# A change to a kernel

A Trainium2 kernel in Tile for eight cores. Each change is traced through the code before it is run; then its result is given, and at the end why.

## The inputs

From the reference program:

~~~python
kernel_name = 'mk_prb_d2_jaxref_r8_5742ad'
~~~

The reference program's inputs, by name, type and shape, before any split over the cores:

~~~text
L0_attn_X: bfloat16 [2, 1024, 512]
L0_attn_Wq: bfloat16 [512, 512]
L0_attn_Wk: bfloat16 [512, 128]
L0_attn_Wv: bfloat16 [512, 128]
L0_attn_Wo: bfloat16 [512, 512]
L0_ffn_W: bfloat16 [512, 512]
L0_ffn_bias: bfloat16 [512]
L0_ffn_A: bfloat16 [16, 16, 512]
L0_ffn_Bf: bfloat16 [16, 512, 16]
L0_ffn_coeffs: bfloat16 [16]
L0_ffn_scales: bfloat16 [16]
L1_attn_bv_q: bfloat16 [4, 128]
L1_attn_bv_k: bfloat16 [4, 128]
L1_attn_bv_v: bfloat16 [4, 128]
L1_ffn_router_w: bfloat16 [512, 16]
L1_ffn_router_b: bfloat16 [16]
L1_ffn_router_bias: bfloat16 [16]
L1_ffn_ew1: bfloat16 [16, 512, 128]
L1_ffn_eb1: bfloat16 [16, 128]
L1_ffn_ew2: bfloat16 [16, 512, 128]
L1_ffn_eb2: bfloat16 [16, 128]
L1_ffn_ew3: bfloat16 [16, 128, 512]
L1_ffn_eb3: bfloat16 [16, 512]
L1_ffn_sw1: bfloat16 [512, 256]
L1_ffn_sb1: bfloat16 [256]
L1_ffn_sw2: bfloat16 [512, 256]
L1_ffn_sb2: bfloat16 [256]
L1_ffn_sw3: bfloat16 [256, 512]
L1_ffn_sb3: bfloat16 [512]
~~~

## The kernel

This version passes the check below. Parts that the changes do not touch are left out, as marked.

~~~python
from contextlib import ExitStack
import ml_dtypes
import numpy as np
import concourse.bass as bass
from concourse import mybir
F32 = mybir.dt.float32
BF16 = mybir.dt.bfloat16
I32 = mybir.dt.int32
ALU = mybir.AluOpType
ACTF = mybir.ActivationFunctionType
AX = mybir.AxisListType
GROUPS = [list(range(8))]
NEG = -1.0e30
SHIFT = 300.0
def input_shard_spec():
    eight = ("core_a", "core_b", "hbm")
    return {"L0_ffn_W": (eight, None), "L0_ffn_Bf": (None, eight, None)}
def _tables():
    j = np.arange(64)
    inv = 1.0 / 10000.0 ** (np.arange(8, dtype=np.float32) / 8)
    rope = np.zeros((8, 2, 128, 32), np.float32)
    small = np.zeros((8, 2, 128, 16), np.float32)
    diag = np.zeros((8, 128, 32), np.float32)
    p = np.arange(128)
    for r in range(8):
        for g in range(2):
# ... lines 27 to 33 left out
            key = np.tile(np.arange(8), 2)
# ... lines 35 to 42 left out
    ident = np.eye(128, dtype=np.float32)
# ... lines 44 to 60 left out
def kernel(tc, ins, outs):
# ... lines 62 to 66 left out
    ET = mybir.EngineType
    with ExitStack() as ctx:
        cst = ctx.enter_context(tc.tile_pool(name="cst", bufs=1))
        wk = ctx.enter_context(tc.tile_pool(name="wk", bufs=2))
        pp = ctx.enter_context(tc.tile_pool(name="pp", bufs=6))
        psS = ctx.enter_context(tc.tile_pool(name="psS", bufs=2, space=bass.MemoryType.PSUM))
        psM = ctx.enter_context(tc.tile_pool(name="psM", bufs=2, space=bass.MemoryType.PSUM))
        psO = ctx.enter_context(tc.tile_pool(name="psO", bufs=1, space=bass.MemoryType.PSUM))
        psY = ctx.enter_context(tc.tile_pool(name="psY", bufs=1, space=bass.MemoryType.PSUM))
        ctx.enter_context(tc.manual_schedule(engines={ET.PE, ET.DVE, ET.Activation, ET.SP, ET.Pool}))
        pid = nc.sync.partition_id()
        def sb(shape, dt, name, tag=None, bufs=1):
            return cst.tile(shape, dt, name=name, tag=tag or name, bufs=bufs)
        early = tc.tile_pool(name="early", bufs=1)
        ea = early.__enter__()
        late = []
        def eb(shape, dt, name, tag=None, bufs=1):
            return ea.tile(shape, dt, name=name, tag=tag or name, bufs=bufs)
        def lb(shape, dt, name, tag=None, bufs=1):
            if not late:
                early.__exit__(None, None, None)
                late.append(ctx.enter_context(tc.tile_pool(name="late", bufs=1, reuse_waits="tile")))
            return late[0].tile(shape, dt, name=name, tag=tag or name, bufs=bufs)
        def mtile(shape, dt):
            return psM.tile(shape, dt, name="m", tag="m")
        heavy = []
        def load(out_ap, in_ap, depth=None):
            ins_ = sp.dma_start(out=out_ap, in_=in_ap)
            if depth:
                if len(heavy) >= depth:
                    tc.add_manual_dep(
                        ins_.ins, heavy[-depth].ins.name,
                        mybir.DependencyInfo(mybir.DependencyClass.Sync, mybir.DependencyReason.DATA), reason="queue depth")
                heavy.append(ins_)
            return ins_
        xq = [eb([128, 512], BF16, f"xq{g}") for g in range(2)]
        xr = ins["L0_attn_X"][:, :, :].rearrange("b (i r) d -> r b i d", r=8)
        ident = sb([128, 128], BF16, "ident")
        wkv = eb([128, 2, 4, 128], BF16, "wkv")
        rope = eb([128, 64], F32, "rope")
        wq = eb([128, 4, 512], BF16, "wq")
        maskb = sb([128, 64], BF16, "maskb")
        def load_x(g):
            for b in range(2):
                sp.dma_start(
                    out=xq[g][64 * b : 64 * b + 64, :], in_=xr[bass.ds(pid, 1), b, 64 * g : 64 * g + 64, :].rearrange("o i d -> (o i) d"))
        act.dma_start(out=ident[:], in_=ident_t[:, :])
        load_x(0)
        act.dma_start(out=wkv[:, 0], in_=ins["L0_attn_Wk"][:, :].rearrange("(p k) n -> p k n", k=4))
        act.dma_start(out=wkv[:, 1], in_=ins["L0_attn_Wv"][:, :].rearrange("(p k) n -> p k n", k=4))
        load_x(1)
        sp.dma_start(out=rope[:], in_=rope_t[bass.ds(pid, 1), :, :].rearrange("o p f -> (o p) f"))
        sp.dma_start(out=maskb[:], in_=mask_t[bass.ds(pid, 1), :, :].rearrange("o p f -> (o p) f"))
        sp.dma_start(out=wq[:], in_=ins["L0_attn_Wq"][:, :].rearrange("(p k) n -> p k n", k=4))
        qs = [eb([128, 2, 4, 4, 32], BF16, f"qs{g}") for g in range(2)]
        ks = [eb([128, 8, 32], BF16, f"ks{g}") for g in range(2)]
        vp = [sb([128, 2, 4, 8, 32], BF16, f"vp{g}") for g in range(2)]
# ... lines 124 to 130 left out
        def clear_kq(g):
            dve.memset(ks[g][:], 0.0)
            dve.memset(ks[g][:, :, 16:17], 1.0)
            dve.memset(qs[g][:], 0.0)
        def clear_v(g):
            dve.memset(vp[g][:], 0.0)
            dve.memset(vp[g][:, :, :, :, 16:17], 1.0)
        def clear_rest():
            dve.memset(ones[:], 1.0)
            for g in range(2):
                dve.memset(gm[g][:], -3.0e38)
                dve.memset(gt[g][:], 0.0)
                dve.memset(gt[g][:, 16:17], 1.0)
            dve.memset(btile[:], 0.0)
            dve.memset(b3[:], 0.0)
        clear_kq(0)
        wp = psS.tile([128, 2, 512], F32, name="S", tag="S")
        wv = qs[0][:].rearrange("p h g s d -> p (h g s d)")
        for i in range(16):
            pe.matmul(wp[:, i % 2, :], wv[:, 0:128], wv[:, 0:512], start=True, stop=True, skip_group_check=True)
        clear_v(0)
        clear_kq(1)
        xn = [eb([128, 512], BF16, f"xn{g}") for g in range(2)]
        xnT = [eb([128, 4, 128], BF16, f"xnT{g}") for g in range(2)]
        vown = [eb([128, 128], BF16, f"vown{g}") for g in range(2)]
        kown = [eb([128, 2, 128], BF16, f"kown{g}") for g in range(2)]
        kg = [eb([128, 8, 2, 128], BF16, f"kg{g}") for g in range(2)]
        vg = [eb([128, 8, 128], BF16, f"vg{g}") for g in range(2)]
        kr = [sb([128, 2, 2, 4, 8, 16], BF16, f"kr{g}") for g in range(2)]
        qT0 = [eb([128, 2, 4, 128], BF16, f"qT0{g}") for g in range(2)]
        qT = [sb([128, 2, 4, 128], BF16, f"qT{g}") for g in range(2)]
        cmax = [eb([128, 4, 8], F32, f"cmax{g}") for g in range(2)]
        xF = [sb([128, 512], F32, f"xF{g}") for g in range(2)]
        x1 = [sb([128, 512], F32, f"x1{g}") for g in range(2)]
        def ln_stats(x_ap, name):
            st = wk.tile([128, 6], F32, name=name + "_st")
            dve.bn_stats(out=st[:], in_=x_ap)
            mv = wk.tile([128, 2], F32, name=name + "_mv")
            dve.bn_aggr(out=mv[:], in_=st[:])
            ve = wk.tile([128, 1], F32, name=name + "_ve")
            dve.tensor_scalar(out=ve[:], in0=mv[:, 1:2], scalar1=1e-5, scalar2=None, op0=ALU.add)
            rs = wk.tile([128, 1], F32, name=name + "_rs")
            pool.tensor_tensor(out=rs[:], in0=ve[:], in1=nhalf[:], op=ALU.pow)
            return mv, rs
        def ln_apply(x_ap, out_ap, mv, rs):
            dve.tensor_scalar(out=out_ap, in0=x_ap, scalar1=mv[:, 0:1], scalar2=rs[:], op0=ALU.subtract, op1=ALU.mult)
        def xn_transpose(g):
            tp = mtile([128, 4, 128], BF16)
            xv = xn[g][:].rearrange("p (c k) -> p k c", k=4)
            for c in range(4):
                pe.transpose(tp[:, c, :], xv[:, c, :], ident[:])
            act.copy(out=xnT[g][:], in_=tp[:])
        def do_rope(src, n, g, outs4, name):
            cosA = rope[:, 32 * g : 32 * g + 16]
            sinA = rope[:, 32 * g + 16 : 32 * g + 32]
            t1 = ea.tile([128, n, 16], F32, name=name + "_t1", tag="rt1", bufs=2)
            t2 = ea.tile([128, n, 16], F32, name=name + "_t2", tag="rt2", bufs=2)
            s3 = src.rearrange("p (h d) -> p h d", d=16)
            dve.tensor_tensor(out=t1[:], in0=s3, in1=cosA.unsqueeze(1).to_broadcast([128, n, 16]), op=ALU.mult)
            dve.tensor_tensor(out=t2[:, :, 0:8], in0=s3[:, :, 8:16], in1=sinA[:, 0:8].unsqueeze(1).to_broadcast([128, n, 8]), op=ALU.mult)
            dve.tensor_tensor(out=t2[:, :, 8:16], in0=s3[:, :, 0:8], in1=sinA[:, 8:16].unsqueeze(1).to_broadcast([128, n, 8]), op=ALU.mult)
            outs4(t1, t2)
        def kv_proj(g):
            kv = mtile([128, 2, 128], F32)
            for n in range(2):
                for c in range(4):
                    pe.matmul(kv[:, n, :], xnT[g][:, c, :], wkv[:, n, c, :], start=(c == 0), stop=(c == 3))
            act.copy(out=vown[g][:], in_=kv[:, 1, :])
            return kv
        def k_rope(g, kv):
            def fin(t1, t2):
                dve.tensor_tensor(out=ks[g][:, :, 0:16], in0=t1[:], in1=t2[:], op=ALU.add)
            do_rope(kv[:, 0, :], 8, g, fin, "rk")
        def k_transpose(g):
            tp = mtile([128, 2, 128], BF16)
            for h in range(2):
                pe.transpose(tp[:, h, :], ks[g][:, 4 * h : 4 * h + 4, :].rearrange("p k d -> p (k d)"), ident[:])
            act.copy(out=kown[g][:], in_=tp[:])
        def kv_gather(g):
            with tc.collective(replica_groups=GROUPS, shared_outs=[kg[g][:], vg[g][:]], sems=2) as cc:
                i1 = cc.remote_dma_broadcast_einops(
                    kg[g][:].rearrange("p r h i -> p r (h i)"), kown[g][:].rearrange("p h i -> p (h i)"),
                    remote_sem=cc.sems[0], repeat="R p f -> S p R f")
                i2 = cc.remote_dma_broadcast_einops(
                    vg[g][:], vown[g][:], remote_sem=cc.sems[1], repeat="R (k r) f -> S (R r) k f", sizes={"r": 16})
                cc.wait_inc(cc.sems[0], i1, acquire=[kg[g][:]])
                cc.wait_inc(cc.sems[1], i2, acquire=[vg[g][:]])
        def k_unpack(g, b):
            for h in range(2):
                dve.tensor_copy(
                    out=kr[g][:, b, h].rearrange("p k r i -> p r k i"),
                    in_=kg[g][:, :, h, 64 * b : 64 * b + 64].rearrange("p r (k i) -> p r k i", k=4))
        def v_unpack(g):
            dve.tensor_copy(
                out=vp[g][:, :, :, :, 0:16].rearrange("p b k h d -> p (b k) h d"),
                in_=vg[g][:].rearrange("p k (h d) -> p k h d", d=16))
        def q_transpose(g, dst, h, eng):
            tp = mtile([128, 4, 128], BF16)
            for gg in range(4):
                pe.transpose(tp[:, gg, :], qs[g][:, h, gg, :, :].rearrange("p s d -> p (s d)"), ident[:])
            if eng is act:
                act.copy(out=dst[:, h], in_=tp[:])
            else:
                dve.tensor_copy(out=dst[:, h], in_=tp[:])
        def q_proj(g):
            qp = mtile([128, 512], F32)
            for c in range(4):
                pe.matmul(qp[:], xnT[g][:, c, :], wq[:, c, :], start=(c == 0), stop=(c == 3))
            return qp
        def q_rope(g, qp):
            def fin(t1, t2):
                for h in range(2):
                    o4 = qs[g][:, h, :, :, 0:16].rearrange("p g s d -> p s g d")
                    a4 = t1[:, 16 * h : 16 * h + 16, :].rearrange("p (s g) d -> p s g d", s=4)
                    b4 = t2[:, 16 * h : 16 * h + 16, :].rearrange("p (s g) d -> p s g d", s=4)
                    dve.tensor_tensor(out=o4, in0=a4, in1=b4, op=ALU.add)
            do_rope(qp[:], 32, g, fin, "rq")
        def shift_scores(g, sp2):
            S = psS.tile([128, 2, 512], F32, name="S", tag="S")
            for s2 in range(2):
                s = 2 * sp2 + s2
                for hg in range(8):
                    h, gg = hg // 4, hg % 4
                    pe.matmul(
                        S[:, s2, hg * 16 : hg * 16 + 16].rearrange("p (b r) -> p b r", b=2), qT0[g][32 * s : 32 * s + 32, h, gg, :],
                        kg[0][32 * s : 32 * s + 32, :, h, :].rearrange("p r (b i) -> p b r i", b=2)[:, :, :, 0],
                        start=(hg == 0), stop=False, skip_group_check=True)
                pe.matmul(
                    S[:, s2, 0:128].rearrange("p (a k) -> p a k", a=8), ident[:],
                    maskb[:, 16 * g : 16 * g + 16].unsqueeze(1).to_broadcast([128, 8, 16]),
                    start=False, stop=True, skip_group_check=True)
            return S
        def shift_max(g, sp2, S):
            dve.tensor_reduce(
                out=cmax[g][:, 2 * sp2 : 2 * sp2 + 2, :], in_=S[:, :, 0:128].rearrange("p s (a k) -> p s a k", a=8),
                axis=AX.X, op=ALU.max)
        def shift_write(g):
            dve.tensor_scalar(
                out=qs[g][:].rearrange("p h g s d -> p (h g) s d")[:, :, :, 16],
                in0=cmax[g][:].rearrange("p s a -> p a s"), scalar1=SHIFT, scalar2=-1.0, op0=ALU.add, op1=ALU.mult)
        ws = eb([64, 512], BF16, "ws")
        load(ws[:], ins["L0_ffn_W"][:, :])
        bfs = eb([64, 16, 16], BF16, "bfs")
        load(bfs[:], ins["L0_ffn_Bf"][:, :, :].rearrange("e o r -> o e r"))
        amat = eb([128, 2, 512], BF16, "amat")
        load(amat[:], ins["L0_ffn_A"][:, :, :].rearrange("(c e) r d -> (e r) c d", c=2))
        er = eb([16, 256], F32, "er")
        load(er[:], er_t[:, :])
        cw = eb([16, 2], BF16, "cw")
        load(cw[:, 0:1], ins["L0_ffn_coeffs"][:].unsqueeze(1))
        load(cw[:, 1:2], ins["L0_ffn_scales"][:].unsqueeze(1))
        biasB = eb([128, 512], BF16, "biasB")
        load(biasB[:], ins["L0_ffn_bias"][:].partition_broadcast(128))
# ... lines 284 to 286 left out
        bft = eb([128, 2, 64], BF16, "bft")
        def ffn_a():
            cwf = eb([16, 1], F32, "cwf")
            dve.tensor_tensor(out=cwf[:], in0=cw[:, 0:1], in1=cw[:, 1:2], op=ALU.mult)
            wps = mtile([128, 2], F32)
            for c in range(2):
                pe.matmul(wps[:, c : c + 1], er[:, c * 128 : (c + 1) * 128], cwf[:], start=True, stop=True)
            dve.tensor_copy(out=wer[:], in_=wps[:])
        def ffn_b():
            tpb = mtile([128, 2, 64], BF16)
            for c in range(2):
                pe.transpose(tpb[:, c, :], bfs[:, 8 * c : 8 * c + 8, :].rearrange("o e r -> o (e r)"), ident[0:64, 0:64])
            for c in range(2):
                dve.tensor_scalar(out=bft[:, c, :], in0=tpb[:, c, :], scalar1=wer[:, c : c + 1], scalar2=None, op0=ALU.mult)
        def ffn_c():
            wf = mtile([128, 4, 64], F32)
            av = amat[:].rearrange("p c (f k) -> p c k f", k=4)
            wv = ws[:].rearrange("p (f k) -> p k f", k=4)
            for d in range(4):
                for c in range(2):
                    pe.matmul(wf[:, d, :], av[:, c, d, :], bft[:, c, :], start=(c == 0), stop=False)
                pe.matmul(wf[:, d, :], wv[:, d, :], ident[0:64, 0:64], start=False, stop=True)
            dve.tensor_copy(out=wfo[:], in_=wf[:])
            with tc.collective(replica_groups=GROUPS, shared_outs=[wfg[:]], sems=1) as cc:
                i1 = cc.remote_dma_broadcast_einops(
                    wfg[:].rearrange("p r d o -> p r (d o)"), wfo[:].rearrange("p d o -> p (d o)"),
                    remote_sem=cc.sems[0], repeat="R p f -> S p R f")
                cc.wait_inc(cc.sems[0], i1, acquire=[wfg[:]])
        def ffn_x(g):
            fp = mtile([128, 512], F32)
            for c in range(4):
                pe.matmul(fp[:].rearrange("p (r o) -> p r o", r=8), xnT[g][:, c, :], wfg[:, :, c, :], start=(c == 0), stop=(c == 3))
            dve.tensor_tensor(out=xF[g][:], in0=fp[:], in1=xF[g][:], op=ALU.add)
        mv0, rs0 = ln_stats(xq[0][:], "ln0")
        mv1, rs1 = ln_stats(xq[1][:], "ln0")
        ln_apply(xq[0][:], xn[0][:], mv0, rs0)
        xn_transpose(0)
        ln_apply(xq[1][:], xn[1][:], mv1, rs1)
        kv0 = kv_proj(0)
        k_rope(0, kv0)
        xn_transpose(1)
        k_transpose(0)
        kv_gather(0)
        clear_rest()
        kv1 = kv_proj(1)
        k_rope(1, kv1)
        qp0 = q_proj(0)
        k_transpose(1)
        q_rope(0, qp0)
        kv_gather(1)
        qp1 = q_proj(1)
        q_transpose(0, qT0[0], 0, act)
        q_transpose(0, qT0[0], 1, act)
        ffn_a()
        k_unpack(0, 0)
        S0 = shift_scores(0, 0)
        S1 = shift_scores(0, 1)
        shift_max(0, 0, S0)
        ffn_b()
        shift_max(0, 1, S1)
        shift_write(0)
        k_unpack(0, 1)
        q_transpose(0, qT[0], 0, act)
        q_transpose(0, qT[0], 1, act)
        v_unpack(0)
        clear_v(1)
        for g in range(2):
            pool.tensor_tensor(out=xF[g][:], in0=xq[g][:], in1=biasB[:], op=ALU.add)
        gate_u = eb([1, 16], BF16, "gate_u")
        sp.dma_start(out=gate_u[:], in_=kg[1][0:1, 7, 0, 0:16])
        D = 4
        wo = sb([128, 4, 512], BF16, "wo")
        load(wo[:], ins["L0_attn_Wo"][:, :].rearrange("(k p) n -> p k n", p=128), D)
        bvB = eb([128, 512], BF16, "bvB")
        load(bvB[:], ins["L1_attn_bv_v"][:, :].rearrange("h d -> (h d)").partition_broadcast(128), D)
# ... lines 362 to 373 left out
        for n, (ebn, sbn) in enumerate((("L1_ffn_eb1", "L1_ffn_sb1"), ("L1_ffn_eb2", "L1_ffn_sb2"))):
            load(btile[n : n + 1, 0:16, :], ins[ebn][:, :].unsqueeze(0), D)
            load(btile[n : n + 1, 16:18, :], ins[sbn][:].rearrange("(o t i) -> o t i", o=1, t=2), D)
        load(b3[0:16, :], ins["L1_ffn_eb3"][:, :], D)
        load(b3[16:17, :], ins["L1_ffn_sb3"][:].unsqueeze(0), D)
        sw12 = sb([128, 2, 4, 256], BF16, "sw12")
        for n, nm in enumerate(("sw1", "sw2")):
            load(sw12[:, n], ins["L1_ffn_" + nm][:, :].rearrange("(p k) i -> p k i", k=4), D)
        sw3 = sb([128, 2, 512], BF16, "sw3")
        load(sw3[:], ins["L1_ffn_sw3"][:, :].rearrange("(e i) o -> i e o", e=2), D)
        w12 = sb([128, 16, 2, 4, 128], BF16, "w12")
        w3 = sb([128, 16, 512], BF16, "w3")
# ... lines 386 to 392 left out
        qk = sb([128, 4], F32, "qk")
        def bind_a():
            ab = eb([128, 12], BF16, "ab")
            dve.scalar_tensor_tensor(
                out=ab[:], in0=bvT[:].rearrange("p n h -> p (n h)"), scalar=-1.0, in1=bvT[:].rearrange("p n h -> p (n h)"), op0=ALU.mult, op1=ALU.max)
            onesq = eb([128, 128], BF16, "onesq")
            dve.memset(onesq[:], 1.0)
            ap_ = mtile([128, 12], F32)
            pe.matmul(ap_[:], onesq[:], ab[:], start=True, stop=True)
            dve.tensor_copy(out=al[:].rearrange("p n h -> p (n h)"), in_=ap_[:])
            sg = eb([128, 2, 4], F32, "sg")
            dve.tensor_scalar(out=sg[:], in0=bvT[:, 0:2, :], scalar1=0.0, scalar2=2.0, op0=ALU.is_ge, op1=ALU.mult)
            dve.tensor_scalar(out=sg[:], in0=sg[:], scalar1=-1.0, scalar2=None, op0=ALU.add)
            qk2 = eb([128, 4], F32, "qk2")
            cst_scale = float(128.0**-0.5 * 4.0 * 0.5 / (128.0 * 128.0))
            dve.tensor_tensor(out=qk[:], in0=sg[:, 0, :], in1=sg[:, 1, :], op=ALU.mult)
            dve.tensor_tensor(out=qk2[:], in0=al[:, 0, :], in1=al[:, 1, :], op=ALU.mult)
            dve.scalar_tensor_tensor(out=qk[:], in0=qk[:], scalar=cst_scale, in1=qk2[:], op0=ALU.mult, op1=ALU.mult)
        def bind_b():
            sgv = eb([128, 512], F32, "sgv")
            dve.tensor_scalar(out=sgv[:], in0=bvB[:], scalar1=0.0, scalar2=2.0, op0=ALU.is_ge, op1=ALU.mult)
            alv = eb([128, 4], F32, "alv")
            dve.tensor_scalar(out=alv[:], in0=al[:, 2, :], scalar1=0.5 / 128.0, scalar2=None, op0=ALU.mult)
            dve.scalar_tensor_tensor(
                out=vbB[:], in0=sgv[:].rearrange("p (h d) -> p h d", h=4), scalar=-1.0,
                in1=alv[:].unsqueeze(2).to_broadcast([128, 4, 128]), op0=ALU.add, op1=ALU.mult)
            dve.tensor_scalar(out=sw3[:], in0=sw3[:], scalar1=0.5, scalar2=None, op0=ALU.mult)
        mD = maskb[:, 32:48]
        m01 = maskb[:, 48:64]
        Ot = {}
        Pt = {}
        Pl = {}
        oT = {}
        def q0w(G, k):
            q0 = 16 * (k - 4 * G) if k >= 4 * G else 0
            return q0, 64 - q0
        def offsets(u):
            offs = [0]
            for b, h, k in u["items"]:
                offs.append(offs[-1] + 4 * q0w(u["G"], k)[1])
            return offs
        def unit_s(u):
            G, sp2 = u["G"], u["sp2"]
            offs = offsets(u)
            S = psS.tile([128, 2, 512], F32, name="S", tag="S")
            for n, (b, h, k) in enumerate(u["items"]):
                q0, w = q0w(G, k)
                for s2 in range(2):
                    s = 2 * sp2 + s2
                    pe.matmul(
                        S[:, s2, offs[n] : offs[n + 1]].rearrange("p (g w) -> p g w", g=4),
                        kr[k // 4][32 * s : 32 * s + 32, b, h, k % 4, :, :].rearrange("p r i -> p (r i)"),
                        qT[G][32 * s : 32 * s + 32, h, :, 64 * b + q0 : 64 * b + 64],
                        start=True, stop=True, skip_group_check=True)
            tag = "P4" if u["shared"] else "P"
            P = pp.tile([128, 2, 512], BF16, name=tag, tag=tag, bufs=2 if u["shared"] else 6)
            Pl[id(u)] = act.activation(out=P[:], in_=S[:], func=ACTF.Exp, scale=0.25)
            Pt[id(u)] = P
            n = 0
            while n < len(u["items"]):
                b, h, k = u["items"][n]
                m = n + 1
                if k >= 4 * G:
                    q0, w = q0w(G, k)
                    while m < len(u["items"]) and u["items"][m][2] == k:
                        m += 1
                    v = P[:, :, offs[n] : offs[m]].rearrange("p s (g w) -> p s g w", w=w)[:, :, :, 0:16]
                    Pl[id(u)] = dve.tensor_tensor(out=v, in0=v, in1=mD.unsqueeze(1).unsqueeze(1).to_broadcast([128, 2, 4 * (m - n), 16]), op=ALU.min)
                n = m
        def pair_pv(pair, bsel, last=False):
            G = pair[0]["G"]
            offs = offsets(pair[0])
            O = Ot[(G, bsel)]
            first = True
            for n, (b, h, k) in enumerate(pair[0]["items"]):
                if b != bsel:
                    continue
                q0, w = q0w(G, k)
                for u in pair:
                    P = Pt[id(u)]
                    for s2 in range(2):
                        s = 2 * u["sp2"] + s2
                        m = pe.matmul(
                            O[32 * s : 32 * s + 32, h, :, q0:64], vp[k // 4][:, b, k % 4, 4 * h + s, :],
                            P[:, s2, offs[n] : offs[n + 1]].rearrange("p (g w) -> p g w", g=4),
                            start=(h == 0 and k == 0), stop=last, skip_group_check=True)
                        if first:
                            tc.add_manual_dep(
# ... lines 481 to 483 left out
        def o_copy(G, b):
            if G not in oT:
                oT[G] = sb([128, 2, 4, 2, 64], BF16, f"oT{G}")
            dve.tensor_copy(out=oT[G][:, :, :, b, :], in_=Ot[(G, b)][:])
        def norm_steps(G):
            hold = {}
            def a(h):
                tp = mtile([128, 4, 128], BF16)
                for g in range(4):
                    pe.transpose(tp[:, g, :], oT[G][:, h, g].rearrange("p b i -> p (b i)"), ident[:])
                t4 = tp[:].rearrange("p g (s d) -> p g s d", s=4)
                rd = wk.tile([128, 4, 4], F32, name="rd")
                dve.reciprocal(out=rd[:], in_=t4[:, :, :, 16])
                On = wk.tile([128, 256], BF16, name="On")
                dve.tensor_tensor(
                    out=On[:].rearrange("p (s g d) -> p g s d", s=4, g=4), in0=t4[:, :, :, 0:16],
                    in1=rd[:].unsqueeze(3).to_broadcast([128, 4, 4, 16]), op=ALU.mult)
                hold[h] = On
            def t():
                tq = mtile([128, 4, 128], BF16)
                for h in range(2):
                    for c in range(2):
                        pe.transpose(tq[:, 2 * h + c, :], hold[h][:, c * 128 : (c + 1) * 128], ident[:])
                onT = wk.tile([128, 4, 128], BF16, name="onT", bufs=1)
                dve.tensor_copy(out=onT[:], in_=tq[:])
                hold["t"] = onT
            def p():
                px = mtile([128, 512], F32)
                for c in range(4):
                    pe.matmul(px[:], hold["t"][:, c, :], wo[:, c, :], start=(c == 0), stop=(c == 3))
                dve.tensor_tensor(out=x1[G][:], in0=px[:], in1=xF[G][:], op=ALU.add)
            return dict(a0=lambda: a(0), a1=lambda: a(1), t=t, p=p)
        k1r, v1g, p1h = {}, {}, []
        def layer1_steps(G):
# ... lines 518 to 520 left out
            p1 = p1h[0]
            def ln():
                hd["st"] = ln_stats(x1[G][:], "ln1")
            def ap():
                xn1 = wk.tile([128, 512], BF16, name="xn1")
                ln_apply(x1[G][:], xn1[:], *hd["st"])
                hd["xn1"] = xn1
                v1 = lb([128, 512], BF16, f"v1_{G}")
                dve.tensor_tensor(out=v1[:], in0=xn1[:], in1=vbB[:].rearrange("p h d -> p (h d)"), op=ALU.mult)
                hd["v1"] = v1
            def tr():
                xn1 = hd["xn1"]
                x1T = lb([128, 4, 128], BF16, f"x1T_{G}")
# ... lines 534 to 548 left out
                with tc.collective(replica_groups=GROUPS, shared_outs=[k1g[:], v1g[G][:]], sems=2) as cc:
# ... lines 550 to 555 left out
                    cc.wait_inc(cc.sems[1], i2, acquire=[v1g[G][:]])
            def unpack(half):
                if half == 0:
                    k1r[G] = lb([128, 4, 2, 4, 8, 16], BF16, f"k1r_{G}")
                    q1T = lb([128, 4, 128], BF16, f"q1T_{G}")
                    hd["q1T"] = q1T
                    dve.tensor_tensor(out=q1T[:], in0=hd["x1T"][:], in1=qk[:].unsqueeze(2).to_broadcast([128, 4, 128]), op=ALU.mult)
                k1g = hd["k1g"]
                for h in (0, 1) if half == 0 else (2, 3):
                    for b in range(2):
                        dve.tensor_copy(
                            out=k1r[G][:, h, b].rearrange("p k r i -> p r k i"),
                            in_=k1g[:, :, h, 64 * b : 64 * b + 64].rearrange("p r (k i) -> p r k i", k=4))
            def router_a():
                lg = mtile([128, 16], F32)
                for c in range(4):
                    pe.matmul(lg[:], hd["x1P"][:, c, :], rw[:, c, :], start=(c == 0), stop=(c == 3))
                lo = wk.tile([128, 16], F32, name="lo")
                dve.tensor_tensor(out=lo[:], in0=lg[:], in1=rbB[:, 0, :], op=ALU.add)
                mx = wk.tile([128, 1], F32, name="mx")
                dve.tensor_reduce(out=mx[:], in_=lo[:], axis=AX.X, op=ALU.max, negate=True)
                ex = wk.tile([128, 16], F32, name="ex")
                sm = wk.tile([128, 1], F32, name="sm")
                act.activation(out=ex[:], in_=lo[:], func=ACTF.Exp, bias=mx[:], accum_out=sm[:])
                hd["ex"], hd["sm"] = ex, sm
            def router_b():
                rs = wk.tile([128, 1], F32, name="rsm")
                dve.reciprocal(out=rs[:], in_=hd["sm"][:])
                sc = wk.tile([128, 16], F32, name="sc")
                dve.scalar_tensor_tensor(out=sc[:], in0=hd["ex"][:], scalar=rs[:], in1=rbB[:, 1, :], op0=ALU.mult, op1=ALU.add)
                dve.tensor_reduce(out=gm[G][:, 0:4], in_=sc[:].rearrange("p (g e) -> p g e", g=4), axis=AX.X, op=ALU.max)
                g8 = wk.tile([128, 8], F32, name="g8")
                dve.max(out=g8[:], in_=gm[G][:])
                pen = wk.tile([128, 4], F32, name="pen")
                dve.tensor_scalar(out=pen[:], in0=gm[G][:, 0:4], scalar1=g8[:, 1:2], scalar2=NEG, op0=ALU.is_lt, op1=ALU.mult)
                mk = wk.tile([128, 16], F32, name="mk")
# ... lines 592 to 594 left out
                e8 = wk.tile([128, 8], F32, name="e8")
                dve.max(out=e8[:], in_=mk[:])
                dve.scalar_tensor_tensor(out=gt[G][:, 0:16], in0=mk[:], scalar=e8[:, 1:2], in1=sc[:], op0=ALU.is_ge, op1=ALU.mult)
                gh = wk.tile([128, 16], BF16, name="gh")
                dve.tensor_scalar(out=gh[:], in0=gt[G][:, 0:16], scalar1=0.5, scalar2=None, op0=ALU.mult)
                hd["gh"] = gh
                sel = wk.tile([128, 16], BF16, name="sel")
                dve.tensor_scalar(out=sel[:], in0=mk[:], scalar1=e8[:, 1:2], scalar2=None, op0=ALU.is_ge)
                hd["sel"] = sel
            def slots_a():
                cp = mtile([1, 16], F32)
                pe.matmul(cp[:], ones[:], hd["sel"][:], start=True, stop=True)
                key = wk.tile([1, 16], F32, name="key")
                dve.tensor_scalar(out=key[:], in0=cp[:], scalar1=0.5, scalar2=32.0, op0=ALU.is_gt, op1=ALU.mult)
                dve.tensor_tensor(out=key[:], in0=key[:], in1=iota[:], op=ALU.add)
                v8 = wk.tile([1, 8], F32, name="v8")
# ... lines 611 to 621 left out
            def index_of(ix, s):
                return nc.values_load(
                    ix[0:1, s : s + 1], engines=[ET.PE], min_val=0, max_val=15,
                    skip_runtime_bounds_check_because="position found by max_index in a row of 16")
            def gates(base, q):
                if ("gbc", base) not in hd:
                    hd[("gbc", base)] = lb([128, 8, 128], BF16, f"gbc_{G}_{base}", "gbc", 1)
                    hd["e"][base] = {}
                es = hd["e"][base]
                gp = mtile([128, 4, 128], F32)
                for j in range(4):
                    s = 4 * q + j
                    es[s] = index_of(hd["ix"] if base == 0 else hd["ix2"], s)
                    pe.matmul(gp[:, j, :], hd["gh"][:, bass.ds(es[s], 1)].to_broadcast([128, 128]), ident[:], start=True, stop=True, skip_group_check=True)
                act.copy(out=hd[("gbc", base)][:, 4 * q : 4 * q + 4, :], in_=gp[:])
            def yinit():
                tg = mtile([32, 128], BF16)
                pe.transpose(tg[:], gt[G][:], ident[:])
                gT = wk.tile([32, 128], BF16, name="gT")
                dve.tensor_copy(out=gT[:], in_=tg[:])
                hd["gT"] = gT
            def yinit2():
                pe.matmul(hd["Y"][:], hd["gT"][:], b3[:], start=False, stop=False, skip_group_check=True)
            def moe_a(base, ep):
# ... lines 646 to 658 left out
                th = wk.tile([128, 2, 128], BF16, name="th")
                act.activation(out=th[:], in_=p[:, :, 0, :], func=ACTF.Tanh, scale=0.5)
                u = wk.tile([128, 2, 128], BF16, name="u")
                dve.scalar_tensor_tensor(out=u[:], in0=th[:], scalar=1.0, in1=p[:, :, 0, :], op0=ALU.add, op1=ALU.mult)
                v = wk.tile([128, 2, 128], BF16, name="v", bufs=3)
                dve.tensor_tensor(out=v[:], in0=u[:], in1=p[:, :, 1, :], op=ALU.mult)
                hd[("v", base, ep)] = v
            def moe_b(base, ep):
                v = hd[("v", base, ep)]
                if base is None:
                    hh = v
                    hd["Y"] = psY.tile([128, 512], F32, name="Y", tag="Y")
                else:
                    hh = wk.tile([128, 2, 128], BF16, name="hh")
                    dve.tensor_tensor(out=hh[:], in0=v[:], in1=hd[("gbc", base)][:, 2 * ep : 2 * ep + 2, :], op=ALU.mult)
                for e in range(2):
                    rt = sw3[:, e, :] if base is None else w3[:, bass.ds(hd["e"][base][2 * ep + e], 1), :].rearrange("p o i -> p (o i)")
                    pe.matmul(hd["Y"][:], hh[:, e, :], rt, start=(base is None and e == 0), stop=False, skip_group_check=True)
# ... lines 677 to 702 left out
            def at_s(u):
                S = psS.tile([128, 2, 512], F32, name="S", tag="S")
# ... lines 705 to 710 left out
                T = pp.tile([128, 2, 512], BF16, name="P", tag="P")
                for bank in range(2):
                    wmax = max([off + 4 * q0w(G, k)[1] for b, k, bk, off in u if bk == bank], default=0)
                    if wmax == 512 and bank == 0 and max([off + 4 * q0w(G, k)[1] for b, k, bk, off in u if bk == 1], default=0) == 512:
                        act.activation(out=T[:], in_=S[:], func=ACTF.Tanh)
                        break
                    if wmax:
                        act.activation(out=T[:, bank, 0:wmax], in_=S[:, bank, 0:wmax], func=ACTF.Tanh)
                for b, k, bank, off in u:
                    q0, w = q0w(G, k)
                    dve.tensor_scalar(
                        out=p1[:, b, k, :, q0:64], in0=T[:, bank, off : off + 4 * w].rearrange("p (h w) -> p h w", h=4),
                        scalar1=1.0, scalar2=None, op0=ALU.add)
                    if k >= 4 * G:
                        v = p1[:, b, k, :, q0 : q0 + 16]
                        dve.tensor_tensor(out=v, in0=v, in1=m01.unsqueeze(1).to_broadcast([128, 4, 16]), op=ALU.mult)
            def at_pv(u):
                for h in range(4):
                    for b, k, bank, off in u:
                        pe.matmul(
                            hd["Y"][64 * b : 64 * b + 64, h * 128 : (h + 1) * 128], p1[:, b, k, h, :],
                            v1g[k // 4][:, 4 * b + k % 4, h * 128 : (h + 1) * 128], start=False, stop=False, skip_group_check=True)
            def zero_p1():
                for kk in range(1, 4):
                    dve.memset(p1[:, :, kk + 4 * G, :, 0 : 16 * kk], 0.0)
            def fin():
                yo = lb([128, 512], BF16, f"yo_{G}")
                dve.tensor_tensor(out=yo[:], in0=hd["Y"][:], in1=x1[G][:], op=ALU.add)
                fg = lb([128, 8, 512], BF16, f"fg_{G}", "fg", 1)
                with tc.collective(replica_groups=GROUPS, shared_outs=[fg[:]], sems=1) as cc:
                    i1 = cc.remote_dma_broadcast_einops(fg[:], yo[:], remote_sem=cc.sems[0], repeat="R p f -> S p R f")
                    cc.wait_inc(cc.sems[0], i1, acquire=[fg[:]])
                for b in range(2):
                    sp.dma_start(
                        out=out[b, 512 * G : 512 * G + 512, :].rearrange("(i r) d -> i r d", r=8),
                        in_=fg[64 * b : 64 * b + 64, :, :])
            d = dict(ln=ln, ap=ap, tr=tr, rt=router_a, rb=router_b, zp=zero_p1, sl=slots_a, yi=yinit, y2=yinit2,
                     sa=lambda: moe_a(None, 0), sb=lambda: moe_b(None, 0), g0=lambda: gates(0, 0), g1=lambda: gates(0, 1),
                     u0=lambda: unpack(0), u1=lambda: unpack(1), more=more_slots, fin=fin)
            for ep in range(4):
                d[f"m{ep}a"] = lambda ep=ep: moe_a(0, ep)
                d[f"m{ep}b"] = lambda ep=ep: moe_b(0, ep)
            for i, u in enumerate(units1):
                d[f"s{i}"] = lambda u=u: at_s(u)
                d[f"v{i}"] = lambda u=u: at_pv(u)
            d["n"] = len(units1)
            return d
        def unit(G, sp2, items, shared=False):
            return dict(G=G, sp2=sp2, items=items, shared=shared)
        plan = []
        for G in range(2):
            packs = [(0, 1, 3)] if G == 0 else [(0, 1), (2, 3), (4, 5, 7)]
            us = {b: [[unit(G, sp2, [(b, h, k) for k in pk]) for sp2 in range(2)] for h in range(2) for pk in packs] for b in range(2)}
            sh = [unit(G, sp2, [(b, h, 2 if G == 0 else 6) for b in range(2) for h in range(2)], True) for sp2 in range(2)]
            seq = [(pr, 0, None) for pr in us[0]] + [(sh, 0, "o0")] + [(pr, 1, None) for pr in us[1]]
            seq[-1] = (seq[-1][0], 1, sh)
            plan += seq
        L = {}
        def steps(G, names):
            for nm in names.split():
                L[G][nm]()
        def shift1(sp2):
            shift_max(1, sp2, shift_scores(1, sp2))
        def open_layer(G):
            L[G] = dict(norm_steps(G), **layer1_steps(G))
        lo = [
            lambda: q_rope(1, qp1),
            ffn_c,
            lambda: q_transpose(1, qT0[1], 0, act),
            lambda: (q_transpose(1, qT0[1], 1, dve), bind_a()),
            lambda: shift1(0),
            lambda: shift1(1),
            lambda: (shift_write(1), k_unpack(1, 0)),
            lambda: (q_transpose(1, qT[1], 0, act), k_unpack(1, 1)),
            lambda: (q_transpose(1, qT[1], 1, dve), v_unpack(1)),
            lambda: (ffn_x(0), bind_b()),
        ]
        hi = ["a0", "a1", "", "t", "", "p", "ln", "", "ap", "tr", "sa", "rt", "zp", "rb sb", "sl", "yi", "y2 g0", "g1", "m0a", "m1a",
              "m0b u0", "m2a u1", "m1b", "m3a", "m2b", "m3b"]
        def slot(n):
            if n < len(lo):
                if lo[n]:
                    lo[n]()
                return
            n -= len(lo)
            if n == 0:
                open_layer(0)
            if n < len(hi):
                steps(0, hi[n])
            if n == 4:
                ffn_x(1)
        def pv_of(entry):
            pair, b, extra = entry
            G = pair[0]["G"]
            if (G, b) not in Ot:
                Ot[(G, b)] = psO.tile([128, 2, 4, 64], F32, name="O", tag="O")
            pair_pv(pair, b, last=extra is not None)
            if extra == "o0":
                o_copy(G, 0)
            elif extra is not None:
                pair_pv(extra, 1, last=True)
                o_copy(G, 1)
        k = 0
        for n in range(len(plan) + 1):
            if n < len(plan):
                unit_s(plan[n][0][0])
            if n:
                slot(k)
                k += 1
            if n < len(plan):
                unit_s(plan[n][0][1])
            if n:
                pv_of(plan[n - 1])
                slot(k)
                k += 1
        while k < len(lo) + len(hi):
            slot(k)
            k += 1
        open_layer(1)
        steps(0, "s0")
        steps(1, "a0 a1")
        steps(0, "more v0 s1")
        steps(1, "t")
        steps(0, "v1")
        for i in range(2, L[0]["n"]):
            steps(0, f"s{i} v{i}")
        steps(1, "p ln")
        steps(0, "fin")
        steps(1, "ap tr sa rt zp rb sb sl yi y2 g0 g1 m0a m1a m0b m2a u0 m1b u1 m3a s0 m2b s1 m3b")
        n1 = L[1]["n"]
        for i in range(n1):
            if i + 2 < n1:
                steps(1, f"v{i} s{i + 2}")
            else:
                steps(1, f"v{i}")
        steps(1, "more fin")
~~~

## The check

Each version is built for the chip and then run in the instruction-level simulator with its race detector on. The run must end, and the outputs must be finite and agree with the reference within bounds. A version can fail by a data race, a semaphore race, a deadlock, NaN or inf, wrong values, a read of memory that it has not written, or a refusal by the build. The simulator fills memory that was never written with NaN and refuses most reads of bytes that still belong to an earlier tile. Tile gives a tile its slot at its first write; tiles of one tag take their slots in the order in which the code first writes them, while other ready work may be reordered; a deadlock over slots is found when the kernel is built. The race detector takes semaphore waits and drains, with what follows from them, as order. Queue order serves between TensorE's matmuls and transposes, except in the row-tile case below; on another engine it does not order a compute instruction's write after an earlier compute instruction's read, whatever the distance. It also counts as data races, when nothing orders them, two engines on one PSUM bank and 32-partition quadrant, reads included; two matmuls from different row tiles of one tiling mode into one bank and quadrant; and two Pool instructions in which different Q7 cores both read or both write the same 16 partitions, the cores being counted from each operand's start partition. A wait on an engine's compute instruction covers its earlier compute instructions. Most reads of SBUF or PSUM bytes last written under another tensor's name are refused, padding included.

## Change 1, to the kernel above

~~~diff
--- before.py
+++ after.py
@@ -144,10 +144,13 @@
             dve.memset(btile[:], 0.0)
             dve.memset(b3[:], 0.0)
         clear_kq(0)
-        wp = psS.tile([128, 2, 512], F32, name="S", tag="S")
-        wv = qs[0][:].rearrange("p h g s d -> p (h g s d)")
-        for i in range(16):
-            pe.matmul(wp[:, i % 2, :], wv[:, 0:128], wv[:, 0:512], start=True, stop=True, skip_group_check=True)
+        wz = sb([128, 512], BF16, "wz")
+        dve.memset(wz[:], 0.0)
+        def warm(n):
+            wp = psS.tile([128, 2, 512], F32, name="S", tag="S")
+            for i in range(n):
+                pe.matmul(wp[:, i % 2, :], wz[:, 0:128], wz[:], start=True, stop=True, skip_group_check=True)
+        warm(14)
         clear_v(0)
         clear_kq(1)
         xn = [eb([128, 512], BF16, f"xn{g}") for g in range(2)]
@@ -162,9 +165,11 @@
         cmax = [eb([128, 4, 8], F32, f"cmax{g}") for g in range(2)]
         xF = [sb([128, 512], F32, f"xF{g}") for g in range(2)]
         x1 = [sb([128, 512], F32, f"x1{g}") for g in range(2)]
-        def ln_stats(x_ap, name):
+        def ln_bn(x_ap, name):
             st = wk.tile([128, 6], F32, name=name + "_st")
             dve.bn_stats(out=st[:], in_=x_ap)
+            return st
+        def ln_rs(st, name):
             mv = wk.tile([128, 2], F32, name=name + "_mv")
             dve.bn_aggr(out=mv[:], in_=st[:])
             ve = wk.tile([128, 1], F32, name=name + "_ve")
@@ -172,6 +177,8 @@
             rs = wk.tile([128, 1], F32, name=name + "_rs")
             pool.tensor_tensor(out=rs[:], in0=ve[:], in1=nhalf[:], op=ALU.pow)
             return mv, rs
+        def ln_stats(x_ap, name):
+            return ln_rs(ln_bn(x_ap, name), name)
         def ln_apply(x_ap, out_ap, mv, rs):
             dve.tensor_scalar(out=out_ap, in0=x_ap, scalar1=mv[:, 0:1], scalar2=rs[:], op0=ALU.subtract, op1=ALU.mult)
         def xn_transpose(g):
@@ -195,12 +202,12 @@
             for n in range(2):
                 for c in range(4):
                     pe.matmul(kv[:, n, :], xnT[g][:, c, :], wkv[:, n, c, :], start=(c == 0), stop=(c == 3))
-            act.copy(out=vown[g][:], in_=kv[:, 1, :])
             return kv
         def k_rope(g, kv):
             def fin(t1, t2):
                 dve.tensor_tensor(out=ks[g][:, :, 0:16], in0=t1[:], in1=t2[:], op=ALU.add)
             do_rope(kv[:, 0, :], 8, g, fin, "rk")
+            act.copy(out=vown[g][:], in_=kv[:, 1, :])
         def k_transpose(g):
             tp = mtile([128, 2, 128], BF16)
             for h in range(2):
@@ -233,7 +240,7 @@
             else:
                 dve.tensor_copy(out=dst[:, h], in_=tp[:])
         def q_proj(g):
-            qp = mtile([128, 512], F32)
+            qp = (psO, psY)[g].tile([128, 512], F32, name="qp", tag="OY"[g])
             for c in range(4):
                 pe.matmul(qp[:], xnT[g][:, c, :], wq[:, c, :], start=(c == 0), stop=(c == 3))
             return qp
@@ -245,25 +252,21 @@
                     b4 = t2[:, 16 * h : 16 * h + 16, :].rearrange("p (s g) d -> p s g d", s=4)
                     dve.tensor_tensor(out=o4, in0=a4, in1=b4, op=ALU.add)
             do_rope(qp[:], 32, g, fin, "rq")
-        def shift_scores(g, sp2):
-            S = psS.tile([128, 2, 512], F32, name="S", tag="S")
-            for s2 in range(2):
-                s = 2 * sp2 + s2
+        def shift_scores(g):
+            S = mtile([128, 4, 128], F32)
+            for s in range(4):
                 for hg in range(8):
                     h, gg = hg // 4, hg % 4
                     pe.matmul(
-                        S[:, s2, hg * 16 : hg * 16 + 16].rearrange("p (b r) -> p b r", b=2), qT0[g][32 * s : 32 * s + 32, h, gg, :],
+                        S[:, s, hg * 16 : hg * 16 + 16].rearrange("p (b r) -> p b r", b=2), qT0[g][32 * s : 32 * s + 32, h, gg, :],
                         kg[0][32 * s : 32 * s + 32, :, h, :].rearrange("p r (b i) -> p b r i", b=2)[:, :, :, 0],
-                        start=(hg == 0), stop=False, skip_group_check=True)
+                        start=(s == 0 and hg == 0), stop=False, skip_group_check=True)
                 pe.matmul(
-                    S[:, s2, 0:128].rearrange("p (a k) -> p a k", a=8), ident[:],
+                    S[:, s, :].rearrange("p (a k) -> p a k", a=8), ident[:],
                     maskb[:, 16 * g : 16 * g + 16].unsqueeze(1).to_broadcast([128, 8, 16]),
                     start=False, stop=True, skip_group_check=True)
-            return S
-        def shift_max(g, sp2, S):
             dve.tensor_reduce(
-                out=cmax[g][:, 2 * sp2 : 2 * sp2 + 2, :], in_=S[:, :, 0:128].rearrange("p s (a k) -> p s a k", a=8),
-                axis=AX.X, op=ALU.max)
+                out=cmax[g][:], in_=S[:].rearrange("p s (a k) -> p s a k", a=8), axis=AX.X, op=ALU.max)
         def shift_write(g):
             dve.tensor_scalar(
                 out=qs[g][:].rearrange("p h g s d -> p (h g) s d")[:, :, :, 16],
@@ -298,14 +301,19 @@
                 pe.transpose(tpb[:, c, :], bfs[:, 8 * c : 8 * c + 8, :].rearrange("o e r -> o (e r)"), ident[0:64, 0:64])
             for c in range(2):
                 dve.tensor_scalar(out=bft[:, c, :], in0=tpb[:, c, :], scalar1=wer[:, c : c + 1], scalar2=None, op0=ALU.mult)
-        def ffn_c():
-            wf = mtile([128, 4, 64], F32)
+        wfh = []
+        def ffn_c(half):
+            if half == 0:
+                wfh.append(mtile([128, 4, 64], F32))
+            wf = wfh[0]
             av = amat[:].rearrange("p c (f k) -> p c k f", k=4)
             wv = ws[:].rearrange("p (f k) -> p k f", k=4)
-            for d in range(4):
+            for d in (0, 1) if half == 0 else (2, 3):
                 for c in range(2):
                     pe.matmul(wf[:, d, :], av[:, c, d, :], bft[:, c, :], start=(c == 0), stop=False)
                 pe.matmul(wf[:, d, :], wv[:, d, :], ident[0:64, 0:64], start=False, stop=True)
+            if half == 0:
+                return
             dve.tensor_copy(out=wfo[:], in_=wf[:])
             with tc.collective(replica_groups=GROUPS, shared_outs=[wfg[:]], sems=1) as cc:
                 i1 = cc.remote_dma_broadcast_einops(
@@ -317,9 +325,11 @@
             for c in range(4):
                 pe.matmul(fp[:].rearrange("p (r o) -> p r o", r=8), xnT[g][:, c, :], wfg[:, :, c, :], start=(c == 0), stop=(c == 3))
             dve.tensor_tensor(out=xF[g][:], in0=fp[:], in1=xF[g][:], op=ALU.add)
-        mv0, rs0 = ln_stats(xq[0][:], "ln0")
-        mv1, rs1 = ln_stats(xq[1][:], "ln0")
+        bn0 = ln_bn(xq[0][:], "ln0")
+        mv0, rs0 = ln_rs(bn0, "ln0")
+        bn1 = ln_bn(xq[1][:], "ln0")
         ln_apply(xq[0][:], xn[0][:], mv0, rs0)
+        mv1, rs1 = ln_rs(bn1, "ln0")
         xn_transpose(0)
         ln_apply(xq[1][:], xn[1][:], mv1, rs1)
         kv0 = kv_proj(0)
@@ -335,20 +345,19 @@
         q_rope(0, qp0)
         kv_gather(1)
         qp1 = q_proj(1)
+        warm(4)
         q_transpose(0, qT0[0], 0, act)
-        q_transpose(0, qT0[0], 1, act)
-        ffn_a()
+        q_transpose(0, qT0[0], 1, dve)
+        warm(2)
+        shift_scores(0)
         k_unpack(0, 0)
-        S0 = shift_scores(0, 0)
-        S1 = shift_scores(0, 1)
-        shift_max(0, 0, S0)
-        ffn_b()
-        shift_max(0, 1, S1)
         shift_write(0)
-        k_unpack(0, 1)
+        warm(2)
         q_transpose(0, qT[0], 0, act)
         q_transpose(0, qT[0], 1, act)
+        k_unpack(0, 1)
         v_unpack(0)
+        q_rope(1, qp1)
         clear_v(1)
         for g in range(2):
             pool.tensor_tensor(out=xF[g][:], in0=xq[g][:], in1=biasB[:], op=ALU.add)
@@ -416,7 +425,6 @@
             dve.scalar_tensor_tensor(
                 out=vbB[:], in0=sgv[:].rearrange("p (h d) -> p h d", h=4), scalar=-1.0,
                 in1=alv[:].unsqueeze(2).to_broadcast([128, 4, 128]), op0=ALU.add, op1=ALU.mult)
-            dve.tensor_scalar(out=sw3[:], in0=sw3[:], scalar1=0.5, scalar2=None, op0=ALU.mult)
         mD = maskb[:, 32:48]
         m01 = maskb[:, 48:64]
         Ot = {}
@@ -769,23 +777,21 @@
         def steps(G, names):
             for nm in names.split():
                 L[G][nm]()
-        def shift1(sp2):
-            shift_max(1, sp2, shift_scores(1, sp2))
         def open_layer(G):
             L[G] = dict(norm_steps(G), **layer1_steps(G))
         lo = [
-            lambda: q_rope(1, qp1),
-            ffn_c,
-            lambda: q_transpose(1, qT0[1], 0, act),
-            lambda: (q_transpose(1, qT0[1], 1, dve), bind_a()),
-            lambda: shift1(0),
-            lambda: shift1(1),
-            lambda: (shift_write(1), k_unpack(1, 0)),
-            lambda: (q_transpose(1, qT[1], 0, act), k_unpack(1, 1)),
-            lambda: (q_transpose(1, qT[1], 1, dve), v_unpack(1)),
-            lambda: (ffn_x(0), bind_b()),
+            lambda: q_transpose(1, qT0[1], 0, dve),
+            lambda: (q_transpose(1, qT0[1], 1, dve), ffn_a()),
+            None,
+            lambda: shift_scores(1),
+            lambda: (k_unpack(1, 0), shift_write(1), ffn_b()),
+            lambda: (k_unpack(1, 1), q_transpose(1, qT[1], 0, act)),
+            lambda: q_transpose(1, qT[1], 1, dve),
+            lambda: (v_unpack(1), ffn_c(0)),
+            lambda: ffn_c(1),
+            lambda: (bind_a(), bind_b()),
         ]
-        hi = ["a0", "a1", "", "t", "", "p", "ln", "", "ap", "tr", "sa", "rt", "zp", "rb sb", "sl", "yi", "y2 g0", "g1", "m0a", "m1a",
+        hi = ["a0", "a1", "", "t", "FX", "p", "ln", "", "ap", "tr", "sa", "rt", "zp", "rb sb", "sl", "yi", "y2 g0", "g1", "m0a", "m1a",
               "m0b u0", "m2a u1", "m1b", "m3a", "m2b", "m3b"]
         def slot(n):
             if n < len(lo):
@@ -795,9 +801,12 @@
             n -= len(lo)
             if n == 0:
                 open_layer(0)
-            if n < len(hi):
+            if hi[n] == "FX":
+                ffn_x(0)
+                dve.tensor_scalar(out=sw3[:], in0=sw3[:], scalar1=0.5, scalar2=None, op0=ALU.mult)
+            elif n < len(hi):
                 steps(0, hi[n])
-            if n == 4:
+            if n == 6:
                 ffn_x(1)
         def pv_of(entry):
             pair, b, extra = entry
~~~

### Trace

1. The diff, hunk by hunk.
 - New cst tile `wz` [128,512] BF16 (1 KiB per partition) and `warm(n)`, which takes a psS tag "S" tile (two banks).
 - `ln_stats` split into `ln_bn` and `ln_rs`.
 - The `vown` copy moves from `kv_proj` to the end of `k_rope`.
 - `qp` moves from tag "m" to psO tag "O" (g=0) and psY tag "Y" (g=1).
 - `shift_scores` builds all four s in one tag "m" bank, and `shift_max` is folded in.
 - `ffn_c` is split in halves that share `wf`.
 - LN order, the head sequence and `q_rope(1, qp1)` change place.
 - The `sw3` halving moves from `bind_b` to "FX"; `lo`, `hi` and `slot` are rewritten.

2. `wz` and `warm`. `dve.memset(wz[:], 0.0)` covers all 512 columns before any matmul. The operands are [128,128] and [128,512] BF16, and the output is 512 fp32, one bank: legal. In warm(14), i=0 hits bank 0, i=1 bank 1, i=13 bank 1, all with start=True and K=128. Calls 14, 4, 2, 2 take S slots 0, 1, 0, 1. No other engine touches these tiles, and they end at their last matmul. The next S tile is `unit_s` of plan[0]; full-array to row-tile is TensorE queue order. The SBUF growth is 1 KiB and the total cannot be formed from the printed lines.

3. LayerNorm order. `wk` has bufs=2 and there are exactly two each of ln0_st, mv, ve and rs, so mv0 and rs0 survive until `ln_apply(xq[0]...)`. The DVE order is bn0, aggr0, ve0, bn1, apply0, aggr1, ve1. apply0 waits for Pool's rs0, which needs ve0 only. No cycle arises.

4. The `vown` copy. DVE reads kv[:,0,:] and ACT reads kv[:,1,:] of one bank; could they collide? Tile serialises two engines in one bank of a tensor, so the copy follows the rope reads. `k_rope(0)` precedes `kv_gather(0)`, and `k_rope(1)` precedes `kv_gather(1)`, so each `vown[g]` is written before the broadcast reads it.

5. PSUM slots for `qp`. "OY"[0] is "O" and "OY"[1] is "Y". [128,512] F32 is 2 KiB, equal to O [128,2,4,64] and Y [128,512]. The banks sum to psS 4, psM 2, psO 1, psY 1, which is 8. qp0 is last read in `q_rope(0, qp0)`, well before the first `Ot` tile at n=1. qp1 is last read in `q_rope(1, qp1)`, now before the loop; Y is first written in "sb". Every release lies earlier in the code than the next first write, so neither single-slot tag deadlocks.

6. The written-bits in `shift_scores`. S is [128,4,128] F32, 2 KiB. Only s=0, hg=0 has start=True. As the Trainium skill's PSUM page puts it, that clears the bits of the whole bank over the written quadrants, here all four since M=128. s=0, hg=1 writes columns 16:32 with clear bits and overwrites. The mask matmul then adds on 0:128, where the bits are set. s=1, hg=0 writes 128:144, still clear, and overwrites. The last, s=3, hg=7, writes 496:512; its mask adds on 384:512. No stale data enters, and the reduce output [128,4,8] equals `cmax[g]`.

7. Row tiles in that bank. Each s reads `qT0[g][32 * s : 32 * s + 32, ...]` with K=32, so row tiles 0, 32, 64, 96 now write one bank and the same quadrants; before, each s had its own bank. Is that a PSUM conflict? Within one s all eight matmuls share a row tile. Between s=0, hg=7 and s=1, hg=0 stands the mask matmul with stationary `ident[:]`, K=128 and M=128. That is a full-array matmul, in another tiling mode and needing all row groups. TensorE queue order serves from s=0 to the mask and from the mask to s=1, so s=0 is ordered before s=1 through it. The same holds at 1→2 and 2→3. The TensorE page lets matmuls overlap through distinct row groups, and a full-array one shares every group. The suspicion closes only if the detector carries order through that mask matmul; one that compares row-tile pairs without it would report a race. This remains the main doubt.

8. Buffer sequence of tag "m" (two slots). `wf` is held from slot 7 to slot 8 of the plan. Between come `unit_s`, `pv_of` and no mtile, so nothing can stall behind it. Its column groups d=0..3 are disjoint and each group closes before the next opens. `ffn_a` (slot 1) writes `wer`, `ffn_b` (slot 4) writes `bft`, `ffn_c` (7, 8) reads it: the order holds.

9. Head order. `q_transpose(0, qT0[0], 1, dve)` writes before `shift_scores(0)` reads. kg[0] is acquired by `kv_gather(0)` earlier in the code. `shift_write(0)` precedes both qT[0] transposes. k_unpack(0,1) and v_unpack(0) still come before the loop.

10. Slots. The plan has 5 + 13 = 18 entries, and n=1..18 calls `slot` twice, so k = 0..35. `lo` has 10 entries and `hi` 26. Does unguarded `if hi[n] == "FX"` overrun? The largest n is 25, and the closing while loop does not run; the index is legal. `lo[2]` is None and is skipped.

11. Group 1 timing. plan[5], the first G=1 entry, is issued at n=5 after slots 0..7. qT0[1] comes in slots 0 and 1, scores in 3, shift_write in 4, qT[1] in 5 and 6, kr[1] in 4 and 5, vp[1] in 7. All precede the first use. k_unpack(1,0) and shift_write(1) are independent.

12. Late slots. "FX" is hi[4]: `ffn_x(0)` updates xF[0], and "p" at hi[5] reads it. The wfg collective was issued in slot 8. `ffn_x(1)` now runs at n=6 and reads xnT[1] from the early pool. The first printed `lb` is v1 in "ap" at n=8. Lines 518-520 are left out; an `lb` there would not show. xF[1] is needed only after `open_layer(1)`. The `sw3` halving at hi[4] runs once, before "sb" at hi[13]. `bind_a` writes `al` before `bind_b` reads it, and their `eb` tiles come at slot 9, before `open_layer(0)`.

13. Weighing. The slots, indices, written-bits and first writes close. The riskiest new access is the four row tiles in one psM bank; the line that closes it is the per-s mask matmul on `ident[:]`, which separates every change of row tile. A bank race is the runner-up, and space with `wz` a distant third. The forecast is that the version passes.

Verdict before the run: it passes the check (chance of passing: 62 in 100).

### Result

The version failed with a data race.

~~~text
concourse.bass_interp.WorkerRaceCondition: Worker process crashed during simulation: 1 (exit code 1), 2 (exit code 1), 3 (exit code 1), 5 (exit code 1), 6 (exit code 1), 7 (exit code 1), 8 (exit code 1)
Worker 1 raised bass_rust.PsumBankConflict: PSUM bank conflict (core 0): PE WRITE(m_349) and the earlier PE WRITE(m_349) both use PSUM bank 4, partitions 0-31, and nothing orders them: the earlier instruction is PE instruction #144 and engine PE is only synchronized with PE instructions through #124. PSUM collision: two Tensor Engine matmuls from different row tiles (stationary operands at SBUF partitions 0 and 32, tiling mode 32x128) write the same PSUM bank quadrant (partitions 0-127 and 0-127) without ordering. The PE array runs different row tiles of one tiling mode concurrently; on trn2 t [cut]
Prior Instruction I-357 :  PE Matmult out=[dt.float32@m_349_set+112:[[512, 128], [1, 16]]] in=[dt.bfloat16@kg0_187_set+128:[[2048, 32], [64, 2], [256, 8]], dt.bfloat16@qT00_193_set+896:[[1024, 32], [1, 128]]] start_tensor_calc=False stop_tensor_calc=False tile_size=(32, 128) tile_position=(0, 0) ldweights=False  layer=timed_kernel
Current Instruction I-359 :  PE Matmult out=[dt.float32@m_349_set+128:[[512, 128], [1, 16]]] in=[dt.bfloat16@kg0_187_set+65536:[[2048, 32], [64, 2], [256, 8]], dt.bfloat16@qT00_193_set+32768:[[1024, 32], [1, 128]]] start_tensor_calc=False stop_tensor_calc=False tile_size=(32, 128) tile_position=(32, 0) ldweights=False  layer=timed_kernel
Prior Instruction Traceback:
File "kernel.py", line 352, in kernel
shift_scores(0)
File "kernel.py", line 260, in shift_scores
pe.matmul(
~~~

## Trying a fix

Step 7 found this. I-357 is s=0, hg=7 (m_349+112, row tile 0); I-359 is s=1, hg=0 (+128, row tile 32). The full-array mask matmul between them supplies no order: PE is synchronized through #124, not #144. Each s needs its own bank, which two psS tiles supply again.

~~~diff
--- before.py
+++ after.py
@@ -254,18 +254,22 @@
             do_rope(qp[:], 32, g, fin, "rq")
         def shift_scores(g):
-            S = mtile([128, 4, 128], F32)
             for s in range(4):
+                s2 = s % 2
+                if s2 == 0:
+                    S = psS.tile([128, 2, 512], F32, name="S", tag="S")
                 for hg in range(8):
                     h, gg = hg // 4, hg % 4
                     pe.matmul(
-                        S[:, s, hg * 16 : hg * 16 + 16].rearrange("p (b r) -> p b r", b=2), qT0[g][32 * s : 32 * s + 32, h, gg, :],
+                        S[:, s2, hg * 16 : hg * 16 + 16].rearrange("p (b r) -> p b r", b=2), qT0[g][32 * s : 32 * s + 32, h, gg, :],
                         kg[0][32 * s : 32 * s + 32, :, h, :].rearrange("p r (b i) -> p b r i", b=2)[:, :, :, 0],
-                        start=(s == 0 and hg == 0), stop=False, skip_group_check=True)
+                        start=(hg == 0), stop=False, skip_group_check=True)
                 pe.matmul(
-                    S[:, s, :].rearrange("p (a k) -> p a k", a=8), ident[:],
+                    S[:, s2, 0:128].rearrange("p (a k) -> p a k", a=8), ident[:],
                     maskb[:, 16 * g : 16 * g + 16].unsqueeze(1).to_broadcast([128, 8, 16]),
                     start=False, stop=True, skip_group_check=True)
-            dve.tensor_reduce(
-                out=cmax[g][:], in_=S[:].rearrange("p s (a k) -> p s a k", a=8), axis=AX.X, op=ALU.max)
+                if s2 == 1:
+                    dve.tensor_reduce(
+                        out=cmax[g][:, s - 1 : s + 1, :], in_=S[:, :, 0:128].rearrange("p s (a k) -> p s a k", a=8),
+                        axis=AX.X, op=ALU.max)
         def shift_write(g):
             dve.tensor_scalar(
~~~

Each row tile now has its own bank, and a later S tile in that slot waits for the reduce that reads it. The PSUM total stays at eight banks. The start flag returns to each s, since each opens a fresh bank. Both S slots are taken once more inside slot 3 of the loop, and every tile there has its reader directly behind it. A second fault in the reordered head or late slots could still show. Chance of passing: 84 in 100.

The patched version passed the check.

The run confirms that four banks, one per `s`, cure the fault; the patched version was not run on a chip. It adds no wait between row tiles. It gives up the single "m" bank and the single reduce: `shift_scores` takes two "S" tiles again, which contend with those of `unit_s` for the two slots. The rest of the change passed with it, but no hunk was tested alone. The try says that each `s` needs its own bank; that is too strict, since a semaphore wait or a drain between the row tiles would also order them in one bank.

## Why change 1 failed

The deciding rule stands in the check: TensorE queue order does not serve across row tiles of one tiling mode in one bank and quadrant. The message shows that a matmul of another mode in between does not change that: the mask matmul stands between I-357 and I-359. Before the change, `S[:, s2, ...]` gave each `s` its own 2 KiB bank.

On a chip the outcome is unclear (not run). The Trainium skill's PSUM page says that row tiles sharing a bank and quadrant collide and that software must synchronize them.

The trace in hindsight. Step 7 found the place and then leaned the wrong way: "TensorE queue order serves from s=0 to the mask and from the mask to s=1, so s=0 is ordered before s=1 through it." That chained two queue orders into an order between row tiles, the pair that the check excludes with "except in the row-tile case below". No wait, drain or other engine stands between hg=7 of one `s` and hg=0 of the next. Step 7's closing words admitted the gap, yet step 13 named the mask matmul as "the line that closes it".

Asking why the old code had a separate bank per `s2` would have pointed to the fault, and the patched version goes back to that layout.

Step 8 has a small slip: between slots 7 and 8 comes one `unit_s` and no `pv_of`, since `pv_of` runs before slot 7. Its conclusion stands.

To carry over. When a change packs matmuls from different row tiles of one tiling mode into one PSUM bank and quadrant, look for a semaphore wait or a drain that orders them; a full-array TensorE matmul issued between them is not order for the detector.
